# A change to a kernel

A Trainium2 kernel in raw Bass. Each change is traced through the code before it is run; then its result is given, and at the end why.

## The inputs

The reference program's inputs, by name, type and shape:

~~~text
L0_attn_x: float32 [8, 512, 256]
L0_attn_w_qkv: float32 [256, 768]
L0_attn_w_out: float32 [256, 256]
L0_attn_decay_param: float32 [16]
L0_ffn_router_w: float32 [32, 256]
L0_ffn_router_b: float32 [32]
L0_ffn_gate_w: float32 [32, 192, 256]
L0_ffn_up_w: float32 [32, 192, 256]
L0_ffn_down_w: float32 [32, 256, 192]
L0_ffn_shared_gate_w: float32 [192, 256]
L0_ffn_shared_up_w: float32 [192, 256]
L0_ffn_shared_down_w: float32 [256, 192]
~~~

## The kernel

This version passes the check below. Parts that the changes do not touch are left out, as marked.

~~~python
import concourse.bass as bass
from concourse import mybir
from contextlib import ExitStack
def moe_block(nc, x, w_qkv, w_out, decay_param, router_w, router_b, gate_w, up_w, down_w,
              shared_gate_w, shared_up_w, shared_down_w, out):
    f32, f16, i32, u32 = mybir.dt.float32, mybir.dt.float16, mybir.dt.int32, mybir.dt.uint32
    ALU = mybir.AluOpType
    ACT = mybir.ActivationFunctionType
    AX = mybir.AxisListType
    P = 128
    NB, S, H = x.shape
    T = NB * S
    NT = T // P
    TS = S // P
    HC = H // P
    HEADS = decay_param.shape[0]
    D = H // HEADS
    E, I, _ = gate_w.shape
    K = 4
    LN_EPS = 1e-5
    DEN_EPS = 1e-6
    IC = I - P
    GU = 2 * I
    GUW = HC * 2 * GU
    DNW = 4 * H
    EW = GUW + DNW
    NE = E + 1
    PREP = 3
    EARLY = PREP * NB
    ROUTED = T * K // P + E
    TILES = ROUTED + NT
    ROUND = 4
    SCALE = 1.8
    xv = x.rearrange("b (j p) h -> b p j h", p=P)
    ctx = ExitStack()
    with ctx:
        def sb(name, shape, dt):
            return ctx.enter_context(nc.sbuf_tensor(name, shape, dt))
        def ps(name, shape, dt=f32):
            return ctx.enter_context(nc.psum_tensor(name, shape, dt))
        def sem(name):
            return ctx.enter_context(nc.semaphore(name))
        xn2_dram = nc.dram_tensor("xn2_scratch", [T, 2 * H], f16, kind="Internal").ap()
        TERMS = K + 1
        y_dram = nc.dram_tensor("y_scratch", [T * TERMS + ROUTED * P, H], f32, kind="Internal").ap()
# ... lines 46 to 50 left out
        W = sb("W", [P, NE * EW], f16)
        LATE = (NE - EARLY) * EW // 2
        late = W[:, EARLY * EW:NE * EW].bitcast(f32)
        ARENA = 8960
        arena = sb("arena", [P, ARENA], f32)[:, :]
        def carver(region, size):
            at = [0]
            def carve(words):
                a = at[0]
                at[0] += words
                assert at[0] <= size, (at[0], size)
                return region[:, a:at[0]]
            return carve
        carve = carver(late, LATE)
        xnT = carve(HC * S).rearrange("p (c t) -> p c t", c=HC)
        wqkv_sb = carve(HC * 3 * H).rearrange("p (c n) -> p c n", c=HC)
        wout_sb = carve(HC * H).rearrange("p (c n) -> p c n", c=HC)
        kv = [carve(S) for _ in range(HC)]
        kphi = [carve(S) for _ in range(HC)]
        qks = [carve(S) for _ in range(HC)]
        qphi = [carve(S) for _ in range(HC)]
        ksum = [carve(S) for _ in range(HC)]
        kvsum = [carve(S) for _ in range(HC)]
        attn_words = carve(HC * S)
        attnT = attn_words.rearrange("p (c t) -> p c t", c=HC)
        rden_rows = attn_words.rearrange("p (j h) -> p j h", j=TS)
        xn = carve(TS * H).rearrange("p (j h) -> p j h", j=TS)
        blockones_at = carve(P)
        rden = carve(TS * HEADS)
        carve = carver(arena, ARENA)
        gu_nat = carve(PREP * 3 * H).rearrange("p (e m h) -> p e m h", e=PREP, m=3)
        dn_nat = carve(PREP * HC * (I + IC)).rearrange("p (e c i) -> p e c i", e=PREP, c=HC)
        x_sb = [carve(TS * H).rearrange("p (j h) -> p j h", j=TS) for _ in range(2)]
        x1_sb = carve(TS * H).rearrange("p (j h) -> p j h", j=TS)
        xn2 = x1_sb
        xn2_split = carve(TS * H).bitcast(f16).rearrange("p (j s h) -> p j s h", j=TS, s=2)
        xT2 = [carve(H).bitcast(f16).rearrange("p (s c t) -> p s c t", s=2, c=HC) for _ in range(2)]
        STAGED = PREP * (3 * H + HC * (I + IC))
        carve = carver(arena[:, STAGED:], ARENA - STAGED)
        chosen = [carve(E * NT // 2).bitcast(f16) for _ in range(K)]
        dest = carve(E * NT)
        picked = carve(E * NT)
        wide = [carve(2 * H) for _ in range(2)]
        carve = carver(arena[:, STAGED:], K * E * NT // 2)
        lo_hot = [carve(K * P).rearrange("p (k s) -> p k s", k=K) for _ in range(2)]
        DVE_HOT = K - 1
        hi_hot = [carve(ROUTED) for _ in range(DVE_HOT)]
        last_hi_hot = [carve(ROUTED) for _ in range(2)]
        carve = carver(arena, ARENA)
# ... lines 100 to 118 left out
        idx8 = sb("idx8", [P, TS, 8], u32)
        zero = sb("zero", [P, 1], f32)
        carrier = sb("carrier", [P, 1], f32)
        eps = sb("eps", [P, TS], f32)
# ... lines 123 to 127 left out
        before = sb("before", [P, P], f16)
# ... lines 129 to 154 left out
        stats = [sb(f"stats{n}", [P, TS, 6], f32) for n in range(2)]
        mv = [sb(f"mv{n}", [P, TS, 2], f32) for n in range(2)]
        vare = [sb(f"vare{n}", [P, TS], f32) for n in range(2)]
        rstd = [sb(f"rstd{n}", [P, TS], f32) for n in range(2)]
        blockones = blockones_at
        head_sums = blockones.rearrange("p (h d) -> p h d", d=D)[:, :, 0]
# ... lines 161 to 169 left out
        psG = [psK, psQ]
        psA = [psV, psT[2]]
        psY = [psD[:, 0, 0:H], psD[:, 1, 0:H]]
        consts_loaded = sem("consts_loaded")
        wattn_loaded = sem("wattn_loaded")
        x_loaded = [sem(f"x_loaded{n}") for n in range(2)]
        residual_loaded = sem("residual_loaded")
        wstage_loaded = sem("wstage_loaded")
        x1_stored = sem("x1_stored")
        xn2_stored = sem("xn2_stored")
        setup_pool = sem("setup_pool")
        consts_made = sem("consts_made")
        setup_mm = sem("setup_mm")
        setup_act = sem("setup_act")
        setup_dve = sem("setup_dve")
        ln_stats = [sem(f"ln_stats{n}") for n in range(2)]
        ln_aggr = [sem(f"ln_aggr{n}") for n in range(2)]
        ln_vare = [sem(f"ln_vare{n}") for n in range(2)]
        ln_rstd = [sem(f"ln_rstd{n}") for n in range(2)]
        xn_ready = sem("xn_ready")
        xn_transposed = sem("xn_transposed")
        xnT_ready = sem("xnT_ready")
        k_ready, q_ready, v_ready = sem("k_ready"), sem("q_ready"), sem("v_ready")
        k_acted, q_acted = sem("k_acted"), sem("q_acted")
        kphi_done, kv_done, ksum_done = sem("kphi_done"), sem("kv_done"), sem("ksum_done")
        qphi_done, kvsum_done = sem("qphi_done"), sem("kvsum_done")
        qks_done, qkv_done = sem("qks_done"), sem("qkv_done")
        den_ready = sem("den_ready")
        den_clipped, den_inverted = sem("den_clipped"), sem("den_inverted")
        rden_spread, rden_turned = sem("rden_spread"), sem("rden_turned")
        attn_done = sem("attn_done")
        proj_ready = sem("proj_ready")
        x1_done = sem("x1_done")
        xn2_ready = sem("xn2_ready")
        hi_done = sem("hi_done")
        split_done = sem("split_done")
        xn2_transposed = sem("xn2_transposed")
# ... lines 207 to 238 left out
        R_ROUNDS, S_ROUNDS = ROUTED // ROUND, NT // ROUND
        ALL_ROUNDS = R_ROUNDS + S_ROUNDS
        def kind_of(tile, i, kind):
            if kind:
                return kind
            return None if tile < 0 or tile >= TILES else "routed" if tile < ROUTED else "shared"
        def rounds(eng, do):
            do(0, None)
            do(1, None)
            with eng.Fori(2, R_ROUNDS - 2) as i:
                do(i, "routed")
            do(R_ROUNDS - 2, None)
            do(R_ROUNDS - 1, None)
            do(R_ROUNDS, None)
            do(R_ROUNDS + 1, None)
            with eng.Fori(R_ROUNDS + 2, ALL_ROUNDS - 1) as i:
                do(i, "shared")
            do(ALL_ROUNDS - 1, None)
            do(ALL_ROUNDS, None)
        class Step:
            def __init__(self, b, parity, half, before=True, now=True, after=True):
                self.b, self.parity, self.half = b, parity, half
                self.before, self.now, self.after = before, now, after
        def steps(eng, do):
            do(Step(0, 0, 0, before=False))
            with eng.Fori(0, (NB - 2) // 2) as i:
                do(Step(2 * i + 1, 1, i))
                do(Step(2 * i + 2, 0, i + 1))
            do(Step(NB - 1, (NB - 1) % 2, (NB - 1) // 2, after=False))
            do(Step(NB, NB % 2, NB // 2, now=False, after=False))
        def wait_apart(eng, semaphore, value):
            eng.wait_ge(semaphore, value)
            nc.vector.memset(carrier[:, :], 0.0)
        SLOTS = [("prep", n) for n in range(3)] + [("xn", c) for c in range(HC)] + [("prep", n) for n in range(3, 6)] \
            + [("xn2", j) for j in range(TS)] + [("prep", n) for n in range(6, 9)]
        assert len(SLOTS) == 15
        def bank_of(kind, n):
            return psT[SLOTS.index((kind, n)) % 3]
        def evacuated(kind, n, b):
            if kind == "prep":
                return prep_lo, 9 * b + n + 1
            if kind == "xn2":
                return xT2_ready, TS * (b - 1) + n + 1
            return xnT_ready, HC * (b + 1) + n + 1
        def there(kind, st):
            return {"prep": True, "xn2": st.before, "xn": st.after}[kind]
        def wait_bank(eng, kind, n, st):
            slot = SLOTS.index((kind, n))
            for s in range(slot - 3, -1, -3):
                if there(SLOTS[s][0], st):
                    eng.wait_ge(*evacuated(*SLOTS[s], st.b))
                    return
            if st.before:
                eng.wait_ge(*evacuated(*SLOTS[slot % 3 + len(SLOTS) - 3], st.b - 1))
            elif slot % 3 < HC:
                eng.wait_ge(*evacuated("xn", slot % 3, -1))
        def load_experts(eng, which):
            routed = PREP if which is not None else E % PREP
            if which is None:
                which = bass.ds(E - routed, routed)
            for src, dst in ((gate_w[which, 0:P], gu_nat[:, 0:routed, 0]), (gate_w[which, P:I], gu_nat[0:IC, 0:routed, 1]),
                             (up_w[which, 0:P - IC], gu_nat[IC:P, 0:routed, 1]), (up_w[which, P - IC:I], gu_nat[:, 0:routed, 2])):
                eng.dma_start(dst, src.rearrange("e p h -> p e h")).then_inc(wstage_loaded, 16)
            for q in range(routed):
                eng.dma_start(dn_nat[:, q, :, 0:I], down_w[which][q:q + 1].rearrange("e (c p) i -> p (e c) i", p=P)).then_inc(wstage_loaded, 16)
            if routed < PREP:
                for src, dst in ((shared_gate_w[0:P], gu_nat[:, routed, 0]), (shared_gate_w[P:I], gu_nat[0:IC, routed, 1]),
                                 (shared_up_w[0:P - IC], gu_nat[IC:P, routed, 1]), (shared_up_w[P - IC:I], gu_nat[:, routed, 2])):
                    eng.dma_start(dst, src).then_inc(wstage_loaded, 16)
                eng.dma_start(dn_nat[:, routed, :, 0:I], shared_down_w.rearrange("(c p) i -> p c i", p=P)).then_inc(wstage_loaded, 16)
        WSTAGE = 16 * (4 + PREP)
        LATE_STEPS = range(NB + 1, -(-NE // PREP))
        LAST_WSTAGE = WSTAGE * LATE_STEPS[-1] + WSTAGE + 16 * 4
        def staged(b):
            return LAST_WSTAGE if isinstance(b, int) and b == LATE_STEPS[-1] else WSTAGE * b + WSTAGE
        WS = 256.0
        @block.sync
        def _(sp):
            def sp_round(i, kind):
                def tokens(c):
                    t = ROUND * i + c
                    if kind_of(t + ROUND, i, kind) == "shared":
                        sp.wait_ge(x_turned, t + 1)
                        sp.dma_start(xg[c], xn2_tiles[bass.ds(t + ROUND - ROUTED, 1)].rearrange("o p h -> p (o h)")).then_inc(xs_loaded[c], 16)
                def given(c):
                    t = ROUND * i + c
                    if kind_of(t, i, kind) == "shared":
                        if not first:
                            sp.wait_ge(o_done, t - ROUND - ROUTED + 1)
                        sp.dma_start(terms[c], y_v[bass.ds(t - ROUTED, 1)].rearrange("o p k h -> p (o k) h")).then_inc(terms_loaded[c], 16)
                def result(c):
                    t = ROUND * i + c
                    if kind_of(t - ROUND, i, kind) == "shared":
                        j = t - ROUND - ROUTED
                        sp.wait_ge(o_done, j + 1)
                        sp.dma_start(out_tiles[bass.ds(j, 1)].rearrange("o p h -> p (o h)"), o_sb[c]).then_inc(out_stored[c], 16)
# ... lines 335 to 347 left out
                if isinstance(i, int) and i == ALL_ROUNDS:
                    for c in range(ROUND):
                        sp.wait_ge(out_stored[c], 16 * S_ROUNDS)
            sp.dma_start(x_sb[0], xv[0]).then_inc(x_loaded[0], 16)
            sp.dma_start(wqkv_sb, w_qkv.rearrange("(c p) n -> p c n", p=P)).then_inc(wattn_loaded, 16)
            sp.dma_start(x_sb[1], xv[1]).then_inc(x_loaded[1], 16)
            load_experts(sp, bass.ds(0, PREP))
            def step(st):
# ... lines 356 to 377 left out
        def w_halves(e, part):
            off = 2 * part * GU if part < HC else GUW
            width = GU if part < HC else 2 * H
            return W[:, bass.ds(e * EW + off, width)], W[:, bass.ds(e * EW + off + width, width)], width
        @block.gpsimd
        def _(pool):
# ... lines 384 to 386 left out
            nc.gpsimd.memset(mhalf[:, :], -0.5).then_inc(consts_made, 1)
            nc.gpsimd.memset(zero[:, :], 0.0).then_inc(consts_made, 1)
            nc.gpsimd.memset(eps[:, :], LN_EPS).then_inc(consts_made, 1)
            pool.wait_ge(setup_pool, 2)
            nc.gpsimd.affine_select(out=ident32[:, :], in_=ident32[:, :], compare_op=ALU.not_equal, fill=1.0,
                                    base=0, pattern=[[-1, P]], channel_multiplier=1).then_inc(consts_made, 1)
            hv = headsel.rearrange("p (h d) -> p h d", d=D)
            nc.gpsimd.affine_select(out=hv, in_=hv, compare_op=ALU.not_equal, fill=1.0,
                                    base=0, pattern=[[-1, HEADS], [0, D]], channel_multiplier=1).then_inc(consts_made, 1)
            pool.wait_ge(consts_made, 6)
            nc.gpsimd.tensor_copy(ident16[:, :], ident32[:, :]).then_inc(consts_made, 1)
            nc.gpsimd.iota(iota_i[:, :], [[1, ROUTED]], base=0, channel_multiplier=0).then_inc(setup_pool, 1)
# ... lines 399 to 402 left out
            nc.gpsimd.iota(gtab[:, 0:K * NT], [[P, K * NT]], base=P, channel_multiplier=1).then_inc(setup_pool, 1)
            pool.wait_ge(setup_pool, 6)
            nc.gpsimd.tensor_copy(iota_e[:, :], iota_i[:, 0:E]).then_inc(route_made, 1)
            nc.gpsimd.tensor_copy(iota_s[:, :], iota_i[:, :]).then_inc(route_made, 1)
# ... lines 407 to 412 left out
            def hold(semaphore, value):
                if not isinstance(value, int):
                    value = pool.to_reg(value)
                    pool.wait_ge(route_made, 9)
                pool.wait_ge(semaphore, value)
            def pool_round(i, kind):
                for c in range(ROUND):
# ... lines 420 to 422 left out
                        gather(c)
                    if kind_of(t - ROUND, i, kind) == "routed":
                        hold(scur_done, t - ROUND + 1)
                        nc.gpsimd.indirect_dma_start(y_dram[:, :], bass.IndirectOffsetOnAxis(ap=scur[:, c:c + 1], axis=0), y_sb[c], None).then_inc(y_stored[c], 16)
                for c in range(ROUND):
                    t = ROUND * i + c
                    if kind_of(t - 1, i, kind) == "shared":
                        j, r = t - 1 - ROUTED, (c - 1) % ROUND
                        pool.wait_ge(terms_scaled, j + 1)
                        nc.gpsimd.tensor_tensor(terms[r][:, 1:3], terms[r][:, 1:3], terms[r][:, 3:5], ALU.add).then_inc(pairs_added, 1)
                        pool.wait_ge(pairs_added, j + 1)
                        nc.gpsimd.tensor_tensor(terms[r][:, 1], terms[r][:, 1], terms[r][:, 2], ALU.add).then_inc(terms_added, 1)
            def gather(c):
                nc.gpsimd.indirect_dma_start(xg[c], None, xn2_dram[:, :], bass.IndirectOffsetOnAxis(ap=gcur[:, c:c + 1], axis=0)).then_inc(xg_loaded[c], 16)
            def root(n, b):
                pool.wait_ge(ln_aggr[n], TS * b + TS)
                nc.gpsimd.tensor_tensor(vare[n][:, :], mv[n][:, :, 1], eps[:, :], ALU.add).then_inc(ln_vare[n], 1)
                pool.wait_ge(ln_vare[n], b + 1)
                nc.gpsimd.tensor_tensor(rstd[n][:, :], vare[n][:, :], mhalf[:, :], ALU.pow).then_inc(ln_rstd[n], 1)
            def double_tail(b):
                pool.wait_ge(wstage_loaded, staged(b))
                nc.gpsimd.tensor_tensor(dn_nat[:, :, :, I:I + IC], dn_nat[:, :, :, P:I],
                                        zero[:, :].unsqueeze(1).unsqueeze(1).to_broadcast([P, PREP, HC, IC]), ALU.add).then_inc(tail_doubled, 1)
            def k_sum_product(b, c):
                pool.wait_ge(qphi_done, HC * b + c + 1)
                pool.wait_ge(ksum_done, HC * b + c + 1)
                nc.gpsimd.tensor_tensor(qks[c], qphi[c], ksum[c], ALU.mult).then_inc(qks_done, 1)
            def kv_sum_product(b, c):
                pool.wait_ge(kvsum_done, HC * b + c + 1)
                nc.gpsimd.tensor_tensor(kvsum[c], qphi[c], kvsum[c], ALU.mult).then_inc(qkv_done, 1)
            def step(st):
                b = st.b
                if st.after:
                    root(0, b + 1)
                if st.now:
                    k_sum_product(b, 0)
                double_tail(b)
                if st.before:
# ... lines 461 to 463 left out
                if st.before:
                    pool.wait_ge(hi_done, b)
                    nc.gpsimd.tensor_tensor(xn2_split[:, :, 1], xn2, xn2_split[:, :, 0], ALU.subtract).then_inc(split_done, 1)
                if st.now:
                    k_sum_product(b, 1)
                    kv_sum_product(b, 1)
            root(0, 0)
            steps(pool, step)
            for b in LATE_STEPS:
                double_tail(b)
                for n in range(9):
                    m = 9 * b + n
                    hi, lo, width = w_halves(PREP * b + n // 3, n % 3)
                    pool.wait_ge(prep_hi, m + 1)
                    nc.gpsimd.tensor_tensor(lo, wide[m % 2][:, 0:width], hi, ALU.subtract).then_inc(prep_lo, 1)
            pool.wait_ge(xn2_stored, 16 * NB)
            pool.wait_ge(prep_transposed, 9 * (LATE_STEPS[-1] + 1))
            hold(gcur_done, 1)
            for c in range(ROUND):
                gather(c)
            rounds(pool, pool_round)
        @block.scalar
        def _(act):
            act.dma_start(decay_in[:, :], decay_param.rearrange("(h o) -> h o", o=1)).then_inc(consts_loaded, 16)
            act.dma_start(rb_row[:, :], router_b.rearrange("(o e) -> o e", o=1)).then_inc(consts_loaded, 16)
            act.dma_start(rw_nat, router_w).then_inc(consts_loaded, 16)
            act.dma_start(wout_sb, w_out.rearrange("(c p) n -> p c n", p=P)).then_inc(wattn_loaded, 16)
            act.wait_ge(setup_mm, 1)
            nc.scalar.activation(decay[:, :], psK[:, 0:HC], ACT.Exp, scale=-1.0).then_inc(setup_act, 1)
            nc.scalar.activation(blockones, psQ[:, 0:P], ACT.Copy).then_inc(setup_act, 1)
            nc.scalar.activation(rb[:, :], psV[:, 0:E], ACT.Copy).then_inc(setup_act, 1)
            nc.scalar.activation(rwT[:, :, 0, :], psD[:, 0, 0:HC * E].rearrange("p (c e) -> p c e", c=HC), ACT.Copy).then_inc(setup_act, 1)
            def act_round(i, kind):
                for c in range(ROUND):
                    t = ROUND * i + c
                    if kind_of(t, i, kind):
                        act.wait_ge(gu_ready, t + 1)
                        nc.scalar.activation(gate[c % 2], psG[c % 2][:, 0:I], ACT.Silu, scale=1 / WS).then_inc(silu_done, 1)
                    if kind_of(t - 1, i, kind):
                        u = (c - 1) % 2
                        act.wait_ge(a_turned, t)
                        nc.scalar.activation(aT_hi[u], psA[u][:, 0:P], ACT.Copy).then_inc(aT_hi_done, 1)
                        nc.scalar.activation(aT_tail[u][0:IC], psA[u][0:IC, P:2 * P], ACT.Copy).then_inc(aT_hi_done, 1)
                    if kind_of(t - 2, i, kind) == "routed":
                        u = c % 2
                        y = (c - 2) % ROUND
                        act.wait_ge(y_ready, t - 1)
                        if kind or t - 2 >= ROUND:
                            act.wait_ge(y_stored[y], 16 * (i if c >= 2 else i - 1))
                        nc.scalar.activation(y_sb[y], psY[u], ACT.Copy, scale=1 / WS).then_inc(y_done, 1)
                        nc.scalar.activation(scur[:, y:y + 1], stab[:, bass.ds(t - 2, 1)], ACT.Copy).then_inc(scur_done, 1)
                    if kind_of(t - 1, i, kind) == "shared":
                        j, r = t - 1 - ROUTED, (c - 1) % ROUND
                        act.wait_ge(terms_loaded[r], 16 * ((i if c >= 1 else i - 1) - R_ROUNDS + 1))
                        for k in range(1, K):
                            last = nc.scalar.activation(terms[r][:, k], terms[r][:, k], ACT.Copy, scale=share[:, bass.ds(j, 1), k])
                        last.then_inc(terms_scaled, 1)
            def xn_out(b):
                for c in range(HC):
                    act.wait_ge(xn_transposed, HC * b + c + 1)
                    nc.scalar.activation(xnT[:, c, :], bank_of("xn", c)[:, :], ACT.Copy).then_inc(xnT_ready, 1)
            def prep_out(b, n):
                act.wait_ge(prep_transposed, 9 * b + n + 1)
                dst, _, width = w_halves(PREP * b + n // 3, n % 3)
                nc.scalar.activation(dst, bank_of("prep", n)[:, 0:width], ACT.Copy, scale=WS).then_inc(prep_hi, 1)
            def k_parts(b, c):
                act.wait_ge(k_ready, HC * b + c + 1)
                nc.scalar.activation(kv[c], psK[:, :], ACT.Exp)
                nc.scalar.activation(kphi[c], psK[:, :], ACT.Relu).then_inc(k_acted, 1)
            def q_parts(b, c):
                act.wait_ge(q_ready, HC * b + c + 1)
                nc.scalar.activation(qks[c], psQ[:, :], ACT.Exp)
                nc.scalar.activation(qphi[c], psQ[:, :], ACT.Relu).then_inc(q_acted, 1)
            def step(st):
                b = st.b
                if st.before and st.after:
                    act.wait_ge(xn_ready, TS * b)
                    act.dma_start(x_sb[1 - st.parity], xv[bass.ds(b + 1, 1)].rearrange("o p j h -> p (o j) h")).then_inc(x_loaded[1 - st.parity], 16)
                if st.now:
                    k_parts(b, 0)
                if st.before:
                    act.wait_ge(den_inverted, b)
                    nc.scalar.activation(attn_words.rearrange("p (n d) -> p n d", d=D), rden[:, :].unsqueeze(2).to_broadcast([P, TS * HEADS, D]), ACT.Copy).then_inc(rden_spread, 1)
                if st.now:
                    q_parts(b, 0)
                    k_parts(b, 1)
                prep_out(b, 0)
                if st.now:
                    q_parts(b, 1)
                prep_out(b, 1)
                if st.before:
                    act.wait_ge(xn2_ready, TS * b)
                    if not st.now:
                        act.wait_ge(xn2_stored, 16 * (b - 1))
                    nc.scalar.activation(xn2_split[:, :, 0], xn2, ACT.Copy).then_inc(hi_done, 1)
                prep_out(b, 2)
                if st.after:
                    xn_out(b + 1)
                prep_out(b, 3)
                prep_out(b, 4)
                prep_out(b, 5)
                if st.before:
                    for j in range(TS):
                        act.wait_ge(xn2_transposed, TS * (b - 1) + j + 1)
                        nc.scalar.activation(xT2[j % 2].rearrange("p s c t -> p (s c t)"),
                                             bank_of("xn2", j)[:, 0:H].bitcast(f16), ACT.Copy).then_inc(xT2_ready, 1)
                for n in range(6, 9):
                    prep_out(b, n)
            xn_out(0)
            steps(act, step)
            act.wait_ge(share_shifted, 1)
            nc.scalar.activation(share[:, :, :], share[:, :, :], ACT.Exp).then_inc(share_exp, 1)
            def late_out(b, n):
                m = 9 * b + n
                hi, _, width = w_halves(PREP * b + n // 3, n % 3)
                act.wait_ge(prep_transposed, m + 1)
                if m >= 9 * LATE_STEPS[0] + 2:
                    act.wait_ge(prep_lo, m - 1)
                nc.scalar.activation(wide[m % 2][:, 0:width], psT[n % 3][:, 0:width], ACT.Copy, scale=WS)
                nc.scalar.activation(hi, psT[n % 3][:, 0:width], ACT.Copy, scale=WS).then_inc(prep_hi, 1)
            def hot(j, parity):
                k = K - 1
                if not (isinstance(j, int) and j < 2):
                    act.wait_ge(placed, K * j - K)
                nc.scalar.activation(last_hi_hot[parity], iota_s[:, :], ACT.Abs, bias=minus_hi[:, k, bass.ds(j, 1)]).then_inc(distances, 1)
                act.wait_ge(distances, j + 1)
                nc.scalar.activation(last_hi_hot[parity], last_hi_hot[parity], ACT.Relu, bias=number[:, bass.ds(K * j + k, 1)],
                                     scale=minus_number[:, bass.ds(K * j + k, 1)]).then_inc(act_hot_done, 1)
            for n in range(9):
                late_out(LATE_STEPS[0], n)
            act.wait_ge(slots_ready, 2)
            hot(0, 0)
            for n in range(9):
                hot(n + 1, (n + 1) % 2)
                late_out(LATE_STEPS[1], n)
            with act.Fori(5, NT // 2) as i:
                hot(2 * i, 0)
                hot(2 * i + 1, 1)
            rounds(act, act_round)
        @block.vector
        def _(dve):
            def norm_stats(n, src, b):
                for j in range(TS):
                    nc.vector.bn_stats(stats[n][:, j], src[:, j]).then_inc(ln_stats[n], 1)
                wait_apart(dve, ln_stats[n], TS * b + TS)
                for j in range(TS):
                    nc.vector.bn_aggr(mv[n][:, j], stats[n][:, j]).then_inc(ln_aggr[n], 1)
            dve.wait_ge(x_loaded[0], 16)
            norm_stats(0, x_sb[0], 0)
            dve.wait_ge(setup_act, 4)
            nc.vector.tensor_scalar(decay[:, :], decay[:, :], 1.0, None, ALU.add).then_inc(setup_dve, 1)
            nc.vector.tensor_tensor(rwT[:, :, 1, :], psD[:, 0, 0:HC * E].rearrange("p (c e) -> p c e", c=HC),
                                    rwT[:, :, 0, :], ALU.subtract).then_inc(setup_dve, 1)
            dve.wait_ge(setup_dve, 2)
            nc.vector.memset(logits[:, :, :], 0.0).then_inc(logits_done, 1)
            nc.vector.reciprocal(decay[:, :], decay[:, :]).then_inc(setup_dve, 1)
            dve.wait_ge(setup_dve, 3)
            def norm(n, dst, src, b, done):
                dve.wait_ge(ln_rstd[n], b + 1)
                for j in range(TS):
                    nc.vector.tensor_scalar(dst[:, j], src[:, j], mv[n][:, j, 0:1], rstd[n][:, j:j + 1],
                                            ALU.subtract, ALU.mult).then_inc(done, 1)
            def phi(b, c):
                n = HC * b + c
                dve.wait_ge(k_acted, n + 1)
                nc.vector.scalar_tensor_tensor(kphi[c], kv[c], 1.0, kphi[c], ALU.min, ALU.add).then_inc(kphi_done, 1)
                dve.wait_ge(q_acted, n + 1)
                nc.vector.scalar_tensor_tensor(qphi[c], qks[c], 1.0, qphi[c], ALU.min, ALU.add).then_inc(qphi_done, 1)
                dve.wait_ge(kphi_done, n + 1)
                nc.vector.tensor_tensor_scan(ksum[c], decay[:, c:c + 1].to_broadcast([P, S]), kphi[c], 0.0, ALU.mult, ALU.add).then_inc(ksum_done, 1)
            def k_times_v(b, c):
                dve.wait_ge(v_ready, HC * b + c + 1)
                if not (isinstance(b, int) and b == 0):
                    dve.wait_ge(attn_done, HC * b)
                nc.vector.tensor_tensor(kv[c], psV[:, :], kphi[c], ALU.mult).then_inc(kv_done, 1)
            def kv_sum(b, c):
                dve.wait_ge(kv_done, HC * b + c + 1)
                nc.vector.tensor_tensor_scan(kvsum[c], decay[:, c:c + 1].to_broadcast([P, S]), kv[c], 0.0, ALU.mult, ALU.add).then_inc(kvsum_done, 1)
            def prep_out(b, n):
                dve.wait_ge(prep_hi, 9 * b + n + 1)
                hi, dst, width = w_halves(PREP * b + n // 3, n % 3)
                nc.vector.scalar_tensor_tensor(dst, bank_of("prep", n)[:, 0:width], WS, hi, ALU.mult, ALU.subtract).then_inc(prep_lo, 1)
            def step(st):
                b = st.b
                if st.before:
# ... lines 649 to 651 left out
                    nc.vector.reciprocal(rden[:, :], rden[:, :]).then_inc(den_inverted, 1)
                if st.after:
                    dve.wait_ge(x_loaded[1 - st.parity], 16 * ((st.half if st.parity == 0 else st.half + 1) + 1))
                    norm_stats(0, x_sb[1 - st.parity], b + 1)
                if st.before:
                    for c in range(HC):
                        if c == 0:
                            dve.wait_ge(rden_turned, b)
                            dve.wait_ge(qkv_done, HC * b)
                        nc.vector.tensor_tensor(attnT[:, c, :], kvsum[c], psD[:, c, :], ALU.mult).then_inc(attn_done, 1)
                if st.now:
                    phi(b, 0)
                    k_times_v(b, 0)
                if st.before:
                    for h in range(2):
                        if h == 0:
                            dve.wait_ge(residual_loaded, 16 * b)
                        dve.wait_ge(proj_ready, 2 * (b - 1) + h + 1)
                        nc.vector.tensor_tensor(x1_sb[:, 2 * h:2 * h + 2], psD[:, h, :].rearrange("p (j h) -> p j h", h=H),
                                                x1_sb[:, 2 * h:2 * h + 2], ALU.add).then_inc(x1_done, 1)
                    dve.wait_ge(x1_done, 2 * b)
                    norm_stats(1, x1_sb, b - 1)
                if st.after:
                    dve.wait_ge(xn_transposed, HC * b + HC)
                    norm(0, xn, x_sb[1 - st.parity], b + 1, xn_ready)
                if st.now:
                    kv_sum(b, 0)
                prep_out(b, 0)
                prep_out(b, 1)
                if st.before:
                    dve.wait_ge(x1_stored, 16 * b)
                    norm(1, xn2, x1_sb, b - 1, xn2_ready)
                for n in range(2, 6):
                    prep_out(b, n)
                if st.now:
                    phi(b, 1)
                    k_times_v(b, 1)
                    kv_sum(b, 1)
                if st.before:
                    dve.wait_ge(logits_ready, TS * b)
                    nc.vector.tensor_tensor(logits[:, :, :], psD[:, 0, 0:TS * E].rearrange("p (j e) -> p j e", e=E),
                                            rb[:, :].unsqueeze(1).to_broadcast([P, TS, E]), ALU.add).then_inc(logits_done, 1)
                for n in range(6, 9):
                    prep_out(b, n)
                if st.before:
                    wait_apart(dve, logits_done, b + 1)
                    for j in range(TS):
                        nc.vector.max(top8[:, j], logits[:, j]).then_inc(top_done, 1)
                    wait_apart(dve, top_done, TS * b)
                    for j in range(TS):
                        nc.vector.max_index(idx8[:, j], top8[:, j], logits[:, j]).then_inc(topi_done, 1)
# ... lines 703 to 706 left out
            def link(instruction):
                links[0] += 1
                instruction.then_inc(chain, 1)
                dve.wait_ge(chain, links[0])
            def dispatch():
# ... lines 712 to 716 left out
                link(v.tensor_copy(share_sum[:, :], topv[:, :, 0]))
                v.tensor_tensor(share[:, :, :], topv[:, :, :], share_sum[:, :].unsqueeze(2).to_broadcast([P, NT, K]), ALU.subtract).then_inc(share_shifted, 1)
                for k in range(K):
                    v.tensor_tensor(chosen[k].rearrange("p (e j) -> p e j", e=E), topi[:, :, k].unsqueeze(1).to_broadcast([P, E, NT]),
                                    iota_e[:, :].unsqueeze(2).to_broadcast([P, E, NT]), ALU.is_equal).then_inc(chosen_done, 1)
                dve.wait_ge(ranks_ready, 1)
                link(v.tensor_tensor_scan(dest, one[:, :].to_broadcast([P, E * NT]), psD[:, :, :].rearrange("p a b -> p (a b)"), 0.0, ALU.mult, ALU.add))
                dest_v = dest.rearrange("p (e j) -> p e j", e=E)
                v.memset(seen[:, 0:1], 0.0)
                link(v.tensor_copy(seen[:, 1:E], dest_v[:, 0:E - 1, NT - 1]))
                link(v.tensor_tensor(counts[:, :], dest_v[:, :, NT - 1], seen[:, :], ALU.subtract))
                link(v.tensor_scalar(counts_i[:, :], counts[:, :], float(P - 1), None, ALU.add))
                link(v.tensor_scalar(counts_i[:, :], counts_i[:, :], P.bit_length() - 1, None, ALU.arith_shift_right))
                link(v.tensor_copy(counts[:, :], counts_i[:, :]))
                link(v.tensor_tensor_scan(tile_end[:, :], one[:, :].to_broadcast([P, E]), counts[:, :], 0.0, ALU.mult, ALU.add))
                link(v.tensor_tensor(shift[:, :], tile_end[:, :], counts[:, :], ALU.subtract))
                link(v.scalar_tensor_tensor(shift[:, :], shift[:, :], float(P), seen[:, :], ALU.mult, ALU.subtract))
                half = E * NT // 2
                for n, bank in enumerate((psK, psQ)):
                    last = v.tensor_tensor(dest[:, n * half:(n + 1) * half], bank[:, :], dest[:, n * half:(n + 1) * half], ALU.add)
                link(last)
                link(v.tensor_tensor(dest_v, dest_v, shift[:, :].unsqueeze(2).to_broadcast([P, E, NT]), ALU.add))
                for k in range(K):
                    link(v.tensor_tensor(picked, chosen[k], dest, ALU.mult))
# ... lines 741 to 746 left out
                link(v.scalar_tensor_tensor(lo, hi, -float(P), flat, ALU.mult, ALU.add))
                v.tensor_scalar(rest[:, 0:K * NT], hi, -1.0, None, ALU.mult).then_inc(slots_ready, 1)
                v.tensor_scalar(minus_number, number[:, :], -1.0, None, ALU.mult).then_inc(slots_ready, 1)
                for n in range(2):
                    v.tensor_scalar((counts, shift)[n][:, :], tile_end[:, :], row[:, n:n + 1], None, ALU.is_le, ALU.add, accum_out=owner[:, n:n + 1]).then_inc(owner_done, 1)
                dve.wait_ge(owner_turned, 1)
                v.memset(owner_i[:, 0:2], 0)
                v.tensor_scalar(owner_i[:, 2:], psD[0:1, 0, 0:ROUTED], float(E - 1), float(EW), ALU.min, ALU.mult).then_inc(owner_ready, 1)
                def hot(j, parity, first):
                    col = bass.ds(j, 1)
                    if not first:
                        dve.wait_ge(placed, K * j - K)
                    v.tensor_tensor(lo_hot[parity], iota_s[:, 0:P].unsqueeze(1).to_broadcast([P, K, P]),
                                    slot_lo[:, :, col].to_broadcast([P, K, P]), ALU.is_equal)
                    for k in range(DVE_HOT):
                        n = K * j + k
                        if not (first and j == 0):
                            dve.wait_ge(placed, n - K + 1)
                        v.tensor_scalar(hi_hot[k], iota_s[:, :], slot_hi[:, k, col], number[:, bass.ds(n, 1)], ALU.is_equal, ALU.mult).then_inc(hot_done, 1)
                hot(0, 0, True)
                hot(1, 1, True)
# ... lines 768 to 778 left out
                v.tensor_copy(gcur[:, :], gtab[:, 0:ROUND]).then_inc(gcur_done, 1)
                link(v.tensor_scalar(place, iota_s[:, :], float(P), row[:, 2:3], ALU.mult, ALU.add))
                v.scalar_tensor_tensor(place, table, 0.0, place, ALU.is_equal, ALU.mult)
                link(v.tensor_copy(place_i, gtab[:, :]))
                link(v.tensor_scalar(place_i, place_i, K.bit_length() - 1, None, ALU.logical_shift_left))
# ... lines 784 to 789 left out
                link(v.reciprocal(share_sum[:, :], share_sum[:, :]))
                v.scalar_tensor_tensor(share[:, :, :], share[:, :, :], SCALE, share_sum[:, :].unsqueeze(2).to_broadcast([P, NT, K]), ALU.mult, ALU.mult).then_inc(share_done, 1)
                dve.wait_ge(share_done, 1)
            def turn_out(tile, c, kind):
                dve.wait_ge(x_turned, tile + 1)
                nc.vector.tensor_copy(xT[c % 2].rearrange("p s c t -> p (s c t)"), psX[c % 2]).then_inc(xT_done, 1)
                if kind_of(tile + ROUND, None, kind) == "routed":
                    nc.vector.tensor_copy(gcur[:, c % ROUND:c % ROUND + 1], gtab[:, bass.ds(tile + ROUND, 1)]).then_inc(gcur_done, 1)
            def dve_round(i, kind):
                if isinstance(i, int) and i == 0:
                    turn_out(0, 0, None)
                for c in range(ROUND):
# ... lines 802 to 804 left out
                    if kind_of(t - 2, i, kind) == "shared":
                        j, r = t - 2 - ROUTED, (c - 2) % ROUND
                        dve.wait_ge(terms_added, j + 1)
                        nc.vector.scalar_tensor_tensor(terms[r][:, 0], terms[r][:, 0], share[:, bass.ds(j, 1), 0], terms[r][:, 1], ALU.mult, ALU.add).then_inc(o_started, 1)
                    if kind_of(t, i, kind):
                        dve.wait_ge(silu_done, t + 1)
                        nc.vector.scalar_tensor_tensor(act32[c % 2], psG[c % 2][:, I:GU], 1 / WS, gate[c % 2], ALU.mult, ALU.mult).then_inc(a_done, 1)
                    if kind_of(t - 1, i, kind):
                        u = (c - 1) % 2
                        dve.wait_ge(aT_hi_done, 2 * t)
                        nc.vector.tensor_tensor(aT_lo[u], psA[u][:, 0:P], aT_hi[u], ALU.subtract)
                        nc.vector.tensor_tensor(aT_tail[u][IC:P], psA[u][0:IC, P:2 * P], aT_tail[u][0:IC], ALU.subtract).then_inc(aT_lo_done, 1)
                    if kind_of(t - 2, i, kind) == "shared":
                        j, r = t - 2 - ROUTED, (c - 2) % ROUND
                        if kind or j >= ROUND:
                            dve.wait_ge(out_stored[r], 16 * ((i if c >= 2 else i - 1) - R_ROUNDS))
                        dve.wait_ge(o_started, j + 1)
                        dve.wait_ge(y_ready, t - 1)
                        nc.vector.scalar_tensor_tensor(o_sb[r], psY[c % 2], 1 / WS, terms[r][:, 0], ALU.mult, ALU.add).then_inc(o_done, 1)
            norm(0, xn, x_sb[0], 0, xn_ready)
            steps(dve, step)
            dispatch()
            rounds(dve, dve_round)
        @block.tensor
        def _(pe):
            pe.wait_ge(consts_made, 7)
            pe.wait_ge(consts_loaded, 48)
            for c in range(HC):
                nc.tensor.matmul(psK[:, c:c + 1], headsel[:, c * P:(c + 1) * P], decay_in[:, :], start=True, stop=True)
            nc.tensor.matmul(psQ[:, 0:P], headsel[:, 0:P], headsel[:, 0:P], start=True, stop=True)
            nc.tensor.matmul(psV[:, 0:E], ones_row, rb_row[:, :], start=True, stop=True)
            for c in range(HC):
                last = nc.tensor.transpose(psD[:, 0, c * E:(c + 1) * E], rw_nat[:, c * P:(c + 1) * P], ident32[0:E, 0:E])
            last.then_inc(setup_mm, 1)
            def xn_in(b):
                pe.wait_ge(xn_ready, TS * b + TS)
                for c in range(HC):
                    for j in range(TS):
                        last = nc.tensor.transpose(bank_of("xn", c)[:, j * P:(j + 1) * P], xn[:, j, c * P:(c + 1) * P], ident32[:, :])
                    last.then_inc(xn_transposed, 1)
            def prep_in(st, n, late=False):
                if n == 0:
                    pe.wait_ge(wstage_loaded, staged(st.b))
                if n == 2:
                    pe.wait_ge(tail_doubled, st.b + 1)
                if not late:
                    wait_bank(pe, "prep", n, st)
                elif not (st.b == LATE_STEPS[0] and n < 3):
                    pe.wait_ge(prep_hi, 9 * st.b + n - 2)
                bank, q, part = psT[n % 3] if late else bank_of("prep", n), n // 3, n % 3
# ... lines 855 to 863 left out
            def late_and_dispatch():
# ... lines 865 to 879 left out
                last.then_inc(owner_turned, 1)
                def hot(j, parity, first=False, last=False):
                    for k in range(K):
                        if k < DVE_HOT:
                            pe.wait_ge(hot_done, DVE_HOT * j + k + 1)
                        else:
                            pe.wait_ge(act_hot_done, j + 1)
                        nc.tensor.matmul(psV[:, 0:ROUTED], lo_hot[parity][:, k], hi_hot[k] if k < DVE_HOT else last_hi_hot[parity], start=(first and k == 0), stop=(last and k == K - 1)).then_inc(placed, 1)
                hot(0, 0, first=True)
                assert len(LATE_STEPS) == 2
# ... lines 890 to 900 left out
            def turn_in(tile, c, i, kind):
                if kind == "routed":
                    pe.wait_ge(xg_loaded[c % ROUND], 16 * (i + 1 + c // ROUND))
                else:
                    pe.wait_ge(xs_loaded[c % ROUND], 16 * (i + 1 + c // ROUND - R_ROUNDS))
                for n in range(2 * HC):
                    last = nc.tensor.transpose(psX[c % 2][:, n * P:(n + 1) * P], xg[c % ROUND][:, n * P:(n + 1) * P], ident16[:, :])
                last.then_inc(x_turned, 1)
            expert_at = [pe.alloc_register(f"expert_at{n}") for n in range(ROUND + 2)]
            def experts_of(i):
                pe.load(expert_at, owner_i[0:1, bass.ds(ROUND * i, ROUND + 2)])
                return [pe.snap(r, min_val=0, max_val=(E - 1) * EW) for r in expert_at]
# ... lines 913 to 947 left out
            def project(dst, st, c, which, acted, ready):
                n = HC * st.b + c
                if not (isinstance(n, int) and n == 0):
                    pe.wait_ge(acted, n)
                for h in range(HC):
                    last = nc.tensor.matmul(dst[:, :], wqkv_sb[:, h, which * H + c * P:which * H + (c + 1) * P], xnT[:, h, :],
                                            start=(h == 0), stop=(h == HC - 1))
                last.then_inc(ready, 1)
            def step(st):
# ... lines 957 to 989 left out
                if st.after:
                    for c in range(HC):
                        wait_bank(pe, "xn", c, st)
                    xn_in(b + 1)
                for n in range(3, 6):
# ... lines 995 to 1010 left out
            def route(b, j):
                pe.wait_ge(xT2_ready, TS * (b - 1) + j + 1)
                if j == 0:
                    pe.wait_ge(x1_done, 2 * b)
                n = 0
                for sx, sw in ((0, 0), (0, 1), (1, 0)):
                    for c in range(HC):
                        last = nc.tensor.matmul(psD[:, 0, j * E:(j + 1) * E], xT2[j % 2][:, sx, c, :], rwT[:, c, sw, :],
                                                start=(n == 0), stop=(n == 3 * HC - 1))
                        n += 1
                last.then_inc(logits_ready, 1)
            def den(b):
                pe.wait_ge(qks_done, HC * b)
                pe.wait_ge(logits_done, b)
                for c in range(HC):
                    for j in range(TS):
                        n = j * HEADS + c * P // D
                        last = nc.tensor.matmul(psD[:, 0, n:n + P // D], qks[c][:, j * P:(j + 1) * P], head_sums, start=True, stop=True)
                last.then_inc(den_ready, 1)
# ... lines 1030 to 1035 left out
_INS = ['L0_attn_x', 'L0_attn_w_qkv', 'L0_attn_w_out', 'L0_attn_decay_param', 'L0_ffn_router_w', 'L0_ffn_router_b',
        'L0_ffn_gate_w', 'L0_ffn_up_w', 'L0_ffn_down_w', 'L0_ffn_shared_gate_w', 'L0_ffn_shared_up_w', 'L0_ffn_shared_down_w']
_OUTS = [((8, 512, 256), 'float32')]
def kernel(**inputs):
# ... lines 1040 to 1045 left out
    for name in _INS:
        a = _np.ascontiguousarray(inputs[name])
        arrays[f"in_{name}_dram"] = a
        args.append(nc.dram_tensor(f"in_{name}_dram", a.shape, _mybir.dt.from_np(a.dtype), kind="ExternalInput").ap())
    for i, (shape, dtype) in enumerate(_OUTS):
        dt = _mybir.dt.from_np(_np.dtype(dtype))
        args.append(nc.dram_tensor(f"out_{i}_dram", shape, dt, kind="ExternalOutput").ap())
# ... lines 1053 to 1057 left out
~~~

## The check

Each version is built for the chip and then run in the instruction-level simulator with its race detector on. The run must end, and the outputs must be finite and agree with the reference within bounds. A version can fail by a data race, a semaphore race, a deadlock, NaN or inf, wrong values, a read of memory that it has not written, or a refusal by the build. The simulator fills memory that was never written with NaN and refuses most reads of bytes that still belong to an earlier tile.

## Change 1, to the kernel above

~~~diff
--- before.py
+++ after.py
@@ -76,6 +76,7 @@
         rden_rows = attn_words.rearrange("p (j h) -> p j h", j=TS)
         xn = carve(TS * H).rearrange("p (j h) -> p j h", j=TS)
         blockones_at = carve(P)
+        ln_shift = carve(TS)
         rden = carve(TS * HEADS)
         carve = carver(arena, ARENA)
         gu_nat = carve(PREP * 3 * H).rearrange("p (e m h) -> p e m h", e=PREP, m=3)
@@ -185,6 +186,7 @@
         ln_stats = [sem(f"ln_stats{n}") for n in range(2)]
         ln_aggr = [sem(f"ln_aggr{n}") for n in range(2)]
         ln_vare = [sem(f"ln_vare{n}") for n in range(2)]
+        shift_made, shift_ready = sem("shift_made"), sem("shift_ready")
         ln_rstd = [sem(f"ln_rstd{n}") for n in range(2)]
         xn_ready = sem("xn_ready")
         xn_transposed = sem("xn_transposed")
@@ -439,6 +441,11 @@
                 nc.gpsimd.tensor_tensor(vare[n][:, :], mv[n][:, :, 1], eps[:, :], ALU.add).then_inc(ln_vare[n], 1)
                 pool.wait_ge(ln_vare[n], b + 1)
                 nc.gpsimd.tensor_tensor(rstd[n][:, :], vare[n][:, :], mhalf[:, :], ALU.pow).then_inc(ln_rstd[n], 1)
+                if n == 0:
+                    pool.wait_ge(ln_rstd[n], b + 1)
+                    nc.gpsimd.tensor_tensor(ln_shift, mv[n][:, :, 0], rstd[n][:, :], ALU.mult).then_inc(shift_made, 1)
+                    pool.wait_ge(shift_made, b + 1)
+                    nc.gpsimd.tensor_tensor(ln_shift, zero[:, :].to_broadcast([P, TS]), ln_shift, ALU.subtract).then_inc(shift_ready, 1)
             def double_tail(b):
                 pool.wait_ge(wstage_loaded, staged(b))
                 nc.gpsimd.tensor_tensor(dn_nat[:, :, :, I:I + IC], dn_nat[:, :, :, P:I],
@@ -526,6 +533,10 @@
                 act.wait_ge(prep_transposed, 9 * b + n + 1)
                 dst, _, width = w_halves(PREP * b + n // 3, n % 3)
                 nc.scalar.activation(dst, bank_of("prep", n)[:, 0:width], ACT.Copy, scale=WS).then_inc(prep_hi, 1)
+            def first_norm(b, src):
+                act.wait_ge(shift_ready, b + 1)
+                for j in range(TS):
+                    nc.scalar.activation(xn[:, j], src[:, j], ACT.Identity, scale=rstd[0][:, j:j + 1], bias=ln_shift[:, j:j + 1]).then_inc(xn_ready, 1)
             def k_parts(b, c):
                 act.wait_ge(k_ready, HC * b + c + 1)
                 nc.scalar.activation(kv[c], psK[:, :], ACT.Exp)
@@ -547,6 +558,9 @@
                 if st.now:
                     q_parts(b, 0)
                     k_parts(b, 1)
+                if st.after:
+                    act.wait_ge(xn_transposed, HC * b + HC)
+                    first_norm(b + 1, x_sb[1 - st.parity])
                 prep_out(b, 0)
                 if st.now:
                     q_parts(b, 1)
@@ -569,6 +583,7 @@
                                              bank_of("xn2", j)[:, 0:H].bitcast(f16), ACT.Copy).then_inc(xT2_ready, 1)
                 for n in range(6, 9):
                     prep_out(b, n)
+            first_norm(0, x_sb[0])
             xn_out(0)
             steps(act, step)
             act.wait_ge(share_shifted, 1)
@@ -671,9 +686,6 @@
                                                 x1_sb[:, 2 * h:2 * h + 2], ALU.add).then_inc(x1_done, 1)
                     dve.wait_ge(x1_done, 2 * b)
                     norm_stats(1, x1_sb, b - 1)
-                if st.after:
-                    dve.wait_ge(xn_transposed, HC * b + HC)
-                    norm(0, xn, x_sb[1 - st.parity], b + 1, xn_ready)
                 if st.now:
                     kv_sum(b, 0)
                 prep_out(b, 0)
@@ -821,7 +833,6 @@
                         dve.wait_ge(o_started, j + 1)
                         dve.wait_ge(y_ready, t - 1)
                         nc.vector.scalar_tensor_tensor(o_sb[r], psY[c % 2], 1 / WS, terms[r][:, 0], ALU.mult, ALU.add).then_inc(o_done, 1)
-            norm(0, xn, x_sb[0], 0, xn_ready)
             steps(dve, step)
             dispatch()
             rounds(dve, dve_round)
~~~

### Trace

1. Hunks in order.
- Carve: `ln_shift = carve(TS)` goes between `blockones_at` and `rden` in `late`.
- Semaphores: `shift_made` and `shift_ready` are new.
- Pool `root`: for n == 0, two more operations read `mv[0]`, `rstd[0]` and `zero`, and write `ln_shift`.
- Scalar: new `first_norm` reads `x_sb`, `rstd[0]` and `ln_shift`, writes `xn`, and increments `xn_ready`.
- Scalar step: a wait on `xn_transposed`, then `first_norm(b + 1, ...)`, after `k_parts(b, 1)`.
- Scalar prologue: `first_norm(0, x_sb[0])` before `xn_out(0)`.
- Vector step: `norm(0, ...)` and its `xn_transposed` wait are removed.
- Vector prologue: `norm(0, xn, x_sb[0], 0, xn_ready)` is removed.

2. Does the carve fit? With H=256 and S=512, HC=2 and TS=4. The row ranges of `load_experts` fill 128 partitions when 2·IC = 128, so I=192 and EW = 8·192 + 1024 = 2560. The two late steps and the shared expert beside two routed ones give E=32, NE=33. LATE = 9·2560/2 = 11520 words. Used up to `blockones_at`: 1024+1536+512+6·1024+1024+1024+128 = 11392. Adding 4 leaves 124 words for `rden`, which needs 4·HEADS. This fits for HEADS up to 31, and only HEADS=32 among divisors that fitted before would now overflow. Not a likely refusal.

3. Are the `ln_shift` bytes overwritten by weights? Step NB writes experts 24 to 26, which are `late` words 0 to 3839. `ln_shift` lies at 11392 to 11395. The late steps come after every `first_norm`. Closed.

4. Operand legality. `ACT.Identity` takes [P, 1] `scale` and `bias` from SBUF, and the Trainium skill states that an activation computes func(scale·in + bias) with per-partition operands. The pool operations use SBUF only. `zero` is made by the pool before `pool.wait_ge(consts_made, 6)`, well ahead of the root calls. The arithmetic is x·rstd − mean·rstd, the same normalization. Values are sound if each operand is the right block's.

5. Read-after-write in `root`. The product waits on `ln_rstd[n]` ≥ b+1, and the subtraction on `shift_made` ≥ b+1. Scalar waits on `shift_ready` ≥ b+1. `x_sb[0]` was loaded before the vector statistics that precede `ln_aggr`, so scalar's read of it is ordered by that chain. These forward edges hold.

6. Now the waits that left with the removed blocks. The old vector `norm(0, ...)` opened with `dve.wait_ge(ln_rstd[n], b + 1)`. That wait also held vector until the pool had finished reading `mv[0]` for block b. What now keeps vector's next `norm_stats(0, ...)` behind the pool?

7. First trip. Vector runs `norm_stats(0, x_sb[0], 0)`, raising `ln_aggr[0]` to 4. Next it waits on `setup_act` ≥ 4 and `setup_dve`. Then comes `steps(dve, step)` with `Step(0, 0, 0, before=False)`: the `st.before` group is skipped, and the next lines are `dve.wait_ge(x_loaded[1 - st.parity], 16 * ...)`, that is `x_loaded[1]` ≥ 16, and `norm_stats(0, x_sb[1], 1)`. `x_sb[1]` is loaded by sync at the start with no wait. So `nc.vector.bn_aggr(mv[n][:, j], ...)` for block 1 follows without any printed wait on `ln_vare`, `ln_rstd`, `shift_made` or `shift_ready`.

8. Can the setup waits supply that order? `setup_act` comes from scalar after `setup_mm`, which tensor issues after `consts_made` ≥ 7. The seventh `consts_made` is the pool's `tensor_copy(ident16...)`, issued before `root(0, 0)`. That edge reaches a point in the pool ahead of its reads of `mv[0]`, not behind them. `setup_dve` is vector's own. So it does not close.

9. The pool at `root(0, 0)` waits for `ln_aggr[0]` ≥ 4, then reads `mv[0][:, :, 1]` for `vare`, and after two more waits reads `mv[0][:, :, 0]` for `ln_shift`. Vector's block 1 `bn_aggr` writes the same `mv[0]` bytes. Neither side waits for the other: a write against reads with no order. If vector wins, block 0's rows also get block 1's mean.

10. A second place in the same trip. The pool's step 0 begins with `root(0, 1)`, waiting only on `ln_aggr[0]` ≥ 8, and then writes `rstd[0]` and `ln_shift`. Scalar's `first_norm(0, x_sb[0])` waits on `shift_ready` ≥ 1 and reads both four times. The pool waits for no `xn_ready`, so its rewrite is unordered with those reads. Formerly vector itself read `rstd[0]` before it could raise `ln_aggr[0]` to 8, and that program order, now gone, did the work.

11. Middle trip, b = 3. Scalar issues the load of block 4 at the start of its step 3. In step 2 it passed `xn_out(3)`, whose `xn_transposed` wait follows tensor's `pe.wait_ge(xn_ready, TS * b + TS)`, so `first_norm(3)` is complete. Vector waits on that `x_loaded`, so `mv[0]`, `rstd[0]` and `ln_shift` for block 4 are written after all readers of block 3. The loop trips and the last one at b = 6 are closed by this load; only block 1, preloaded by sync, has no such edge.

12. Is there a semaphore fault or a deadlock instead? `ln_aggr[0]`, `ln_rstd[0]` and `xn_ready` each have one incrementing engine. Scalar's new wait for `shift_ready` ≥ b+2 in step b depends on pool `root(0, b+1)`, first in its step, and on vector's `norm_stats`, which precedes `phi(b, 0)`. The removed `xn_transposed` wait reappears on scalar before `xn` is rewritten. No printed cycle is seen; parts of vector's, pool's and tensor's step are left out.

13. Weighing. The missing order on `mv[0]` between vector's block 1 aggregation and pool `root(0, 0)` is present on every schedule, and `rstd[0]`/`ln_shift` against `first_norm(0)` is a second of the same kind. The race detector is expected to report one of these before any value is compared. The forecast is a data race.

Verdict before the run: it fails with a data race (chance of passing: 4 in 100).

### Result

The version failed with a data race.

~~~text
RaceCondition: Single-core race (core 0)
WRITE(mv0) without proper synchronization with prior op READ(mv0) which is Pool instruction #28, but this WRITE is only synchronized with Pool instructions through #14.
Prior Instruction I-474 :  PL TensorTensor wait:S[ln_aggr0]>=4 out=[dt.float32@vare0_set:[[4, 128], [1, 4]]] in=[dt.float32@mv0_set+1:[[8, 128], [2, 4]], dt.float32@eps_set:[[4, 128], [1, 4]]] op=AluOpType.add  update:S[ln_vare0]++1
Current Instruction I-2088 : DVE BNStatsAggregate out=[dt.float32@mv0_set:[[8, 128], [1, 2]]] in=[dt.float32@stats0_set:[[24, 128], [1, 6]]]  update:S[ln_aggr0]++1
~~~

## Trying a fix

Steps 7 to 9 found this fault: the message's write is vector's block 1 `bn_aggr` on `mv0`, its read Pool instruction #28, the `vare0` add; vector is synchronized only through Pool #14. Step 10's unordered rewrite of `rstd[0]` and `ln_shift` needs the same cure.

~~~diff
--- before.py
+++ after.py
@@ -668,4 +668,5 @@
                 if st.after:
                     dve.wait_ge(x_loaded[1 - st.parity], 16 * ((st.half if st.parity == 0 else st.half + 1) + 1))
+                    dve.wait_ge(xn_ready, TS * b + TS)
                     norm_stats(0, x_sb[1 - st.parity], b + 1)
                 if st.before:
~~~

The last `xn_ready` of block b follows scalar's reads and, through `shift_ready`, the pool's reads of `mv[0]`. Vector then writes `mv[0]`, and the pool rewrites `rstd[0]` and `ln_shift` only after the next `ln_aggr[0]`. `first_norm(b)` needs nothing on vector later than step b - 1 (for b = 0, the prologue), and the new wait for it stands in vector's step b, so no cycle appears. The remaining risk is an order in left-out tensor or sync lines that rested on vector raising `xn_ready`. Chance of passing: 86 in 100.

The patched version passed the check.

The run confirms that the one wait leaves no race; the patched version was not run on a chip. It cures both the `mv[0]` race and that on `rstd[0]` and `ln_shift`. The latter was never reported, so no run tested its cure alone. Standing before `bn_stats`, the wait gives up the overlap of block 1's `bn_stats` with `first_norm(0)`; only `bn_aggr` needed it. The feared reliance of left-out tensor or sync lines did not show.

## Why change 1 failed

In the passing kernel, `norm(0, xn, x_sb[0], 0, xn_ready)` stood before `steps(dve, step)` and opened with `dve.wait_ge(ln_rstd[n], b + 1)`, which put the Pool's read of `mv[0]` before block 1's aggregation.

The deciding rule comes from the Trainium skill: engines are ordered only by semaphores, and unsynchronized access is a real hazard. A chip could therefore take block 1's statistics for block 0 (not run).

The trace in hindsight. The forecast was right, by the real cause. Steps 6 to 9 decided it; "through #14" agrees with step 8. Recounted: 11392 words before `ln_shift`, 11520 in all, 124 left; E=32; `ln_aggr[0]` 4 then 8.

Step 2's doubt about HEADS is settled, since the kernel was built and simulated. Step 10's second race was not reported; in the patched version Vector waits on `xn_ready` before it raises `ln_aggr[0]` again, so the Pool cannot rewrite `rstd[0]` early. Step 12's absence of a deadlock rested partly on left-out step lines; the patched version, with one more wait, ran to its end.

To carry over. When work moves from one engine to another, list what the removed block's waits and program order protected, including reuse of its input buffers, and test the first trip, where preloaded data may bypass the edge that orders later trips.
